# A change to a kernel

A Trainium2 kernel in Tile for eight cores. Each change is traced through the code before it is run; then its result is given, and at the end why.

## The reference

~~~python
import numpy as np
import jax
import jax.numpy as jnp
def _softmax(x, axis=-1):
    return jax.nn.softmax(x, axis=axis)
def _gelu(x):
    return jax.nn.gelu(x, approximate=True)
def _silu(x):
    return jax.nn.silu(x)
def _sigmoid(x):
    return jax.nn.sigmoid(x)
def _layernorm(x, axis=-1, eps=1e-05):
    m = jnp.mean(x, axis=axis, keepdims=True)
    v = jnp.var(x, axis=axis, keepdims=True)
    return (x - m) / jnp.sqrt(v + eps)
def _scatter_add(tgt, idx, src, axis=0):
    return tgt.at[idx].add(src)
def _segment_sum(src, seg, n):
    return jax.ops.segment_sum(src, seg, n)
kernel_name = 'mk_recurrent_d1_jaxref_r8_319757'
def setup_float32(seed: int=0):
    np.random.seed(seed)
    _w = jnp.asarray
    def _L0_attn_setup():
        import jax, jax.numpy as jnp
        import numpy as np
        D_MODEL = 128
        N_SCALES = 2
        R_MIN, R_MAX = (0.9, 0.999)
        TH_MIN, TH_MAX = (0.01, 1.0)
        B, S, D_IN = (4, 512, 128)
        D_PER = D_MODEL // N_SCALES
        def _scan_op(q_i, q_j):
            a_i, b_i = q_i
            a_j, b_j = q_j
            return (a_i * a_j, a_j * b_i + b_j)
        key = jax.random.key(0)
        ks = jax.random.split(key, 16)
        scale = 1.0 / np.sqrt(D_IN)
        inp = {'x': jax.random.normal(ks[0], (B, S, D_IN), jnp.float32)}
        k = 1
        for i in range(N_SCALES):
            inp[f'W_re{i}'] = jax.random.normal(ks[k], (D_IN, D_PER), jnp.float32) * scale
            k += 1
            inp[f'b_re{i}'] = jnp.zeros((D_PER,), jnp.float32)
            inp[f'W_im{i}'] = jax.random.normal(ks[k], (D_IN, D_PER), jnp.float32) * scale
            k += 1
            inp[f'b_im{i}'] = jnp.zeros((D_PER,), jnp.float32)
        inp['W_gate'] = jax.random.normal(ks[k], (D_MODEL, D_MODEL), jnp.float32) * (1.0 / np.sqrt(D_MODEL))
        inp['b_gate'] = jnp.zeros((D_MODEL,), jnp.float32)
        return inp
    _L0_attn_in = _L0_attn_setup()
    def _L0_ffn_setup():
        import jax, jax.numpy as jnp
        import numpy as np
        B, T, D = (1, 128, 128)
        E, S, H = (8, 2, 512)
        key = jax.random.key(0)
        kx, kg, k1, k2, k3 = jax.random.split(key, 5)
        X = jax.random.normal(kx, (B, T, D), jnp.float32)
        Wg = jax.random.normal(kg, (D, E), jnp.float32) * 0.02
        bg = jnp.zeros((E,), jnp.float32)
        W1 = jax.random.normal(k1, (E, D, H), jnp.float32) * 0.02
        W3 = jax.random.normal(k3, (E, D, H), jnp.float32) * 0.02
        W2 = jax.random.normal(k2, (E, H, D), jnp.float32) * 0.02
        return {'X': X, 'Wg': Wg, 'bg': bg, 'W1': W1, 'W2': W2, 'W3': W3}
    _L0_ffn_in = _L0_ffn_setup()
    _d = {'L0_attn_x': _L0_attn_in['x'], 'L0_attn_W_re0': _L0_attn_in['W_re0'], 'L0_attn_b_re0': _L0_attn_in['b_re0'], 'L0_attn_W_im0': _L0_attn_in['W_im0'], 'L0_attn_b_im0': _L0_attn_in['b_im0'], 'L0_attn_W_re1': _L0_attn_in['W_re1'], 'L0_attn_b_re1': _L0_attn_in['b_re1'], 'L0_attn_W_im1': _L0_attn_in['W_im1'], 'L0_attn_b_im1': _L0_attn_in['b_im1'], 'L0_attn_W_gate': _L0_attn_in['W_gate'], 'L0_attn_b_gate': _L0_attn_in['b_gate'], 'L0_ffn_Wg': _L0_ffn_in['Wg'], 'L0_ffn_bg': _L0_ffn_in['bg'], 'L0_ffn_W1': _L0_ffn_in['W1'], 'L0_ffn_W2': _L0_ffn_in['W2'], 'L0_ffn_W3': _L0_ffn_in['W3']}
    _x0 = _d['L0_attn_x']
    _d['L0_attn_x'] = jax.random.normal(jax.random.fold_in(jax.random.key(0), 1), (16, 256, 128), dtype=_x0.dtype)
    del _x0
    return _d
def reference_float32(L0_attn_x, L0_attn_W_re0, L0_attn_b_re0, L0_attn_W_im0, L0_attn_b_im0, L0_attn_W_re1, L0_attn_b_re1, L0_attn_W_im1, L0_attn_b_im1, L0_attn_W_gate, L0_attn_b_gate, L0_ffn_Wg, L0_ffn_bg, L0_ffn_W1, L0_ffn_W2, L0_ffn_W3):
    def _L0_attn_ref(x, W_re0, b_re0, W_im0, b_im0, W_re1, b_re1, W_im1, b_im1, W_gate, b_gate):
        import jax, jax.numpy as jnp
        import numpy as np
        D_MODEL = 128
        N_SCALES = 2
        R_MIN, R_MAX = (0.9, 0.999)
        TH_MIN, TH_MAX = (0.01, 1.0)
        B, S, D_IN = (4, 512, 128)
        D_PER = D_MODEL // N_SCALES
        def _scan_op(q_i, q_j):
            a_i, b_i = q_i
            a_j, b_j = q_j
            return (a_i * a_j, a_j * b_i + b_j)
        r_vals = np.linspace(R_MAX, R_MIN, N_SCALES)
        th_vals = np.linspace(TH_MIN, TH_MAX, N_SCALES)
        Ws = [(W_re0, b_re0, W_im0, b_im0), (W_re1, b_re1, W_im1, b_im1)]
        h_scales = []
        for i in range(N_SCALES):
            r = float(r_vals[i])
            theta = float(th_vals[i])
            a_c = np.complex64(r * np.exp(1j * theta))
            W_re, b_re, W_im, b_im = Ws[i]
            b = (x @ W_re + b_re + 1j * (x @ W_im + b_im)).astype(jnp.complex64) * (1.0 - r)
            a = jnp.full(b.shape, a_c, dtype=jnp.complex64)
            _, h = jax.lax.associative_scan(_scan_op, (a, b), axis=1)
            h_scales.append(h.real)
        h = jnp.concatenate(h_scales, axis=-1)
        gate = jax.nn.sigmoid(h @ W_gate + b_gate)
        return gate * h
    def _L0_ffn_ref(X, Wg, bg, W1, W2, W3):
        import jax, jax.numpy as jnp
        import numpy as np
        B, T, D = (1, 128, 128)
        E, S, H = (8, 2, 512)
        logits = jnp.einsum('btd,de->bte', X, Wg) + bg
        topv, topi = jax.lax.top_k(logits, S)
        w = jax.nn.softmax(topv, axis=-1)
        xs = X[:, :, None, :] * w[..., None]
        out = X
        for e in range(E):
            h = jax.nn.silu(jnp.einsum('btsd,dh->btsh', xs, W1[e])) * jnp.einsum('btsd,dh->btsh', xs, W3[e])
            y = jnp.einsum('btsh,hd->btsd', h, W2[e])
            mask = (topi == e)[..., None]
            out = out + jnp.where(mask, y, 0.0).sum(axis=2)
        return out
    x = L0_attn_x
    xn = _layernorm(x, axis=-1)
    s = _L0_attn_ref(xn, L0_attn_W_re0, L0_attn_b_re0, L0_attn_W_im0, L0_attn_b_im0, L0_attn_W_re1, L0_attn_b_re1, L0_attn_W_im1, L0_attn_b_im1, L0_attn_W_gate, L0_attn_b_gate)
    g = _silu(_L0_ffn_ref(xn, L0_ffn_Wg, L0_ffn_bg, L0_ffn_W1, L0_ffn_W2, L0_ffn_W3))
    x = x + s * g
    return x
_drawn_inputs = setup_float32
def setup_float32(seed=0):
    import zlib
    import numpy as np
    out = dict(_drawn_inputs(seed))
    spreads = {'L0_attn_b_re0': (0.0, 0.8),
     'L0_attn_b_im0': (0.0, 0.8),
     'L0_attn_b_re1': (0.0, 0.8),
     'L0_attn_b_im1': (0.0, 0.8),
     'L0_attn_b_gate': (0.0, 0.8),
     'L0_ffn_bg': (0.0, 0.8)}
    factors = {'L0_attn_W_re0': 8.0,
     'L0_attn_W_im0': 8.0,
     'L0_attn_W_gate': 8.0,
     'L0_ffn_Wg': 8.0,
     'L0_ffn_W1': 8.0,
     'L0_ffn_W2': 8.0,
     'L0_ffn_W3': 8.0}
    for name, (base, spread) in spreads.items():
        noise = np.random.default_rng([zlib.crc32(name.encode()), seed]).standard_normal(out[name].shape)
        drawn = base * np.exp(spread * noise) if base else spread * noise
        out[name] = jnp.asarray(drawn.astype(out[name].dtype))
    for name, factor in factors.items():
        out[name] = (out[name] * factor).astype(out[name].dtype)
    return out
def setup_inputs():
    return {k: jnp.asarray(v).astype(jnp.bfloat16) for k, v in setup_float32(0).items()}
def reference(**inputs):
    out = reference_float32(**{k: v.astype(jnp.float32) for k, v in inputs.items()})
    return jax.tree.map(lambda v: v.astype(jnp.bfloat16), out)
~~~

## The kernel

This version passes the check below.

~~~python
import ml_dtypes
import numpy as np
from concourse import bass, dve_ops, mybir
from concourse.libnrt import (
    PhysicalAddress,
    get_dma_mask_from_physical,
    logical_to_physical_core_id,
)
AF = mybir.ActivationFunctionType
OP = mybir.AluOpType
AX = mybir.AxisListType
BF = mybir.dt.bfloat16
F16 = mybir.dt.float16
F32 = mybir.dt.float32
I32 = mybir.dt.int32
U16 = mybir.dt.uint16
ET = mybir.EngineType
E, D, H = 8, 128, 512
CAP = 256
PADC = 264
BIG = 3.38e38
RND16 = 1.5 * 2.0 ** 27
R_SC = (0.999, 0.9)
TH_SC = (0.01, 1.0)
GRP = ((0, 2), (2, 4), (4, 6), (6, 8))
def input_shard_spec():
    return {"L0_attn_x": (("core_a", "core_b", "hbm"), None, None)}
def _scan_consts():
    p = np.arange(128)
    out = np.zeros((128, 4, 3, 128))
    for s in range(2):
        r, th = R_SC[s], TH_SC[s]
        for i, d in enumerate((-1, 0, 1)):
            k = 2 * (p[None, :] - p[:, None]) + d
            mag = np.where(k >= 0, 0.5 * (1 - r) * r ** np.maximum(k, 0), 0.0)
            out[:, 2 * s, i] = mag * np.cos(th * k)
            out[:, 2 * s + 1, i] = -mag * np.sin(th * k)
    return out.reshape(128, -1).astype(ml_dtypes.bfloat16)
def kernel(tc, ins, outs):
    nc = tc.nc
    out = outs[0]
    P = "L0_attn_"
    x = ins[P + "x"]
    tt_d = nc.inline_tensor(_scan_consts(), name="k_scan")
    pe, act, dve, pool, sp = nc.tensor, nc.scalar, nc.vector, nc.gpsimd, nc.sync
    with (
        tc.sbuf_pool(name="sb", bufs=1) as sb,
        tc.sbuf_pool(name="wk", bufs=5) as wk,
        tc.psum_pool(name="psa", bufs=2) as psA,
        tc.psum_pool(name="psb", bufs=3) as psB,
        tc.psum_pool(name="psy", bufs=1) as psY,
        tc.psum_pool(name="psx", bufs=1) as psX,
    ):
        x_sb = sb.tile([128, 4, 128], BF, name="x_sb")
        recv = [sb.tile([128, 8, 256], BF, name=f"recv{h}") for h in range(2)]
        ctx = tc.manual_schedule(engines={ET.PE, ET.Activation, ET.DVE, ET.Pool})
        ctx.__enter__()
        zero = sb.tile([128, 512], BF, name="zero")
        dve.memset(zero[:], 0.0)
        dif_i = sb.tile([128, 128], I32, name="dif_i")
        pool.iota(dif_i[:], [[1, 128]], base=0, channel_multiplier=-1)
        tie = sb.tile([128, 4, E], I32, name="tie")
        pool.iota(tie[:], [[0, 4], [-1, E]], base=7, channel_multiplier=0)
        e2_i = sb.tile([128, 4, E], I32, name="e2_i")
        pool.iota(e2_i[:], [[0, 4], [2, E]], base=0, channel_multiplier=0)
        eb_i = sb.tile([128, 16], I32, name="eb_i")
        pool.iota(eb_i[:], [[0, 2], [256, E]], base=0, channel_multiplier=0)
        val_i = sb.tile([128, 8], I32, name="val_i")
        pool.iota(val_i[:], [[256, 2], [0, 2], [128, 2]], base=0, channel_multiplier=1)
        it_i = sb.tile([128, 128], I32, name="it_i")
        pool.iota(it_i[:], [[0, 8], [1, 16]], base=0, channel_multiplier=0)
        col_i = sb.tile([128, 128], I32, name="col_i")
        pool.iota(col_i[:], [[16, 128]], base=0, channel_multiplier=0)
        blk_i = sb.tile([128, 8], I32, name="blk_i")
        pool.iota(blk_i[:], [[-16, 8]], base=0, channel_multiplier=1)
        eye = sb.tile([128, 128], BF, name="eye")
        dve.tensor_scalar(eye[:], dif_i[:], 0.0, None, OP.is_equal)
        cen = sb.tile([128, 128], BF, name="cen")
        dve.tensor_scalar(cen[:], dif_i[:], 0.0, 1.0 / 128, OP.is_equal, OP.subtract)
        low = sb.tile([128, 128], BF, name="low")
        dve.tensor_scalar(low[:], dif_i[:], 0.0, None, OP.is_gt)
        one = sb.tile([128, 128], BF, name="one")
        dve.memset(one[:], 1.0)
        eb = sb.tile([128, 4 * E], BF, name="eb")
        dve.tensor_copy(eb[:], e2_i[:].rearrange("p a b -> p (a b)"))
        m75 = sb.tile([128, 4 * E], BF, name="m75")
        dve.memset(m75[:], -7.5 / 128)
        eb75 = sb.tile([128, 16], F32, name="eb75")
        dve.tensor_scalar(eb75[:], eb_i[:], 7.5, None, OP.subtract)
        val = sb.tile([128, 8], F32, name="val")
        dve.tensor_copy(val[:], val_i[:])
        it16 = sb.tile([128, 128], F16, name="it16")
        dve.tensor_scalar(it16[:], it_i[:], 7.5, None, OP.subtract)
        col16 = sb.tile([128, 128], F16, name="col16")
        dve.tensor_copy(col16[:], col_i[:])
        blk_f = sb.tile([128, 8], I32, name="blk_f")
        dve.tensor_scalar(blk_f[:], blk_i[:], 4, None, OP.arith_shift_right)
        sel_i = sb.tile([128, 128], I32, name="sel_i")
        dve.tensor_scalar(sel_i[:], dif_i[:], 15, None, OP.bitwise_and)
        blk = sb.tile([128, 8], F32, name="blk")
        dve.tensor_scalar(blk[:], blk_f[:], 0.0, None, OP.is_equal)
        sel = sb.tile([128, 128], F16, name="sel")
        dve.tensor_scalar(sel[:], sel_i[:], 0.0, None, OP.is_equal)
        eye, cen, low, one = eye[:], cen[:], low[:], one[:]
        it16, col16 = it16[:], col16[:]
        with tc.collective(
            replica_groups=[list(range(8))], shared_outs=[r[:] for r in recv], sems=2
        ) as cc:
            sp.dma_start(
                out=x_sb[:].rearrange("p (b c) d -> p b (c d)", c=2),
                in_=x.rearrange("b (p c) d -> p b (c d)", c=2),
            )
            act.preload_act_table_set("sqrt_and_others")
            wg = sb.tile([128, E], BF, name="wg")
            act.dma_start(out=wg[:], in_=ins["L0_ffn_Wg"][:, :])
            bg = sb.tile([128, E], BF, name="bg")
            act.dma_start(out=bg[:], in_=ins["L0_ffn_bg"][:].partition_broadcast(128))
            wb = sb.tile([128, 4, 64], BF, name="wb")
            bb = sb.tile([128, 4, 64], BF, name="bb")
            pool.memset(bb[:], 0.0)
            names = ("re0", "im0", "re1", "im1")
            for i, nm in enumerate(names):
                pool.dma_start(out=wb[:, i, :], in_=ins[P + "W_" + nm][:, :])
            w1 = sb.tile([128, E, H], BF, name="w1")
            w3 = sb.tile([128, E, H], BF, name="w3")
            w2 = sb.tile([128, E, 4, D], BF, name="w2")
            W1, W3 = (ins["L0_ffn_" + k].rearrange("e d h -> d e h") for k in ("W1", "W3"))
            W2 = ins["L0_ffn_W2"].rearrange("e (p j) d -> p e j d", j=4)
            tt = sb.tile([128, 4, 384], BF, name="tt")
            wgate = sb.tile([128, 128], BF, name="wgate")
            bgate = sb.tile([128, 128], BF, name="bgate")
            pool.memset(bgate[:], 0.0)
            def load_w(lo, hi):
                sl = slice(lo, hi)
                sp.dma_start(out=w1[:, sl], in_=W1[:, sl])
                sp.dma_start(out=w3[:, sl], in_=W3[:, sl])
                sp.dma_start(out=w2[:, sl], in_=W2[:, sl])
            load_w(0, 1)
            load_w(1, 2)
            load_w(2, 4)
            for i, nm in enumerate(names):
                sp.dma_start(out=bb[0:1, i, :], in_=ins[P + "b_" + nm][:].unsqueeze(0))
            load_w(4, 6)
            load_w(6, 8)
            sp.dma_start(out=tt[:].rearrange("p a b -> p (a b)"), in_=tt_d[:, :])
            sp.dma_start(out=wgate[:], in_=ins[P + "W_gate"][:, :])
            sp.dma_start(out=bgate[0:1], in_=ins[P + "b_gate"][:].unsqueeze(0))
            rpe = [pe.shape_register(i) for i in range(16)]
            ract = [[act.shape_register(2 * i + k) for k in range(2)] for i in range(16)]
            rdve = [[dve.shape_register(2 * i + k) for k in range(2)] for i in range(16)]
            kpe = [pe.to_reg(1)]
            kact = [act.to_reg(v) for v in (1, 2, CAP, PADC)]
            kdve = [dve.to_reg(v) for v in (1, 2, CAP, PADC)]
            why = "counts of at most 256 tokens and their prefix sums, by construction"
            def load(row, eng, mx, mn):
                return nc.values_load_multi_w_load_instructions(
                    row[0:1, :], engines=(eng,), min_val=mn, max_val=mx,
                    skip_runtime_bounds_check_because=why)[1]
            def shapes(eng, regs, k, cnt, lo_, hi_):
                for i in range(lo_, hi_, 2):
                    eng.move_shape(regs[i] + regs[i + 1],
                                   [[(k[0], cnt[j]), (s, k[1]), (k[0], k[0]), (k[0], k[0])]
                                    for j in (i, i + 1) for s in k[2:]])
            eps = sb.tile([128, 1], F32, name="eps")
            dve.memset(eps[:], 1e-5)
            idx = [sb.tile([128, 4, 34], U16, name=f"idx{b}") for b in range(2)]
            idy = [sb.tile([128, 34], U16, name=f"idy{b}") for b in range(2)]
            yall = [sb.tile([128, 768], BF, name=f"yall{b}") for b in range(2)]
            y_ps = [psY.tile([128, 512], F32, name=f"y_ps{k}") for k in range(2)]
            def warm(n_):
                for k in range(n_):
                    pe.matmul(y_ps[k % 2][:], zero[:, 0:128], zero[:])
            warm(4)
            rst = sb.tile([128, 2, E], F32, name="rst")
            pool.memset(rst[:], 1.0)
            pool.memset(rst[:, :, 0:1], 0.0)
            for b in range(2):
                pool.memset(idx[b][:, :, 32:34], 0)
                pool.memset(idy[b][:, 32:34], 0)
            pool.memset(yall[0][:], 0.0)
            ps_xt = psB.tile([128, 512], BF, name="ps_xt", tag="B")
            for c in range(4):
                pe.transpose(ps_xt[:, c * 128:(c + 1) * 128], x_sb[:, c, :], eye)
            ps_wg = psB.tile([128, E], F32, name="ps_wg", tag="B")
            pe.matmul(ps_wg[:], cen, wg[:])
            xt = sb.tile([128, 512], BF, name="xt")
            warm(2)
            for i in range(2):
                act.copy(xt[:, i * 256:(i + 1) * 256], ps_xt[:, i * 256:(i + 1) * 256])
            st = sb.tile([128, 4, 6], F32, name="st")
            mv = sb.tile([128, 4, 2], F32, name="mv")
            wghl = sb.tile([128, 2, E], BF, name="wghl")
            for c in range(3):
                dve.bn_stats(st[:, c, :], x_sb[:, c, :])
            dve.tensor_copy(wghl[:, 0, :], ps_wg[:])
            dve.bn_stats(st[:, 3, :], x_sb[:, 3, :])
            dve.tensor_tensor(wghl[:, 1, :], ps_wg[:], wghl[:, 0, :], OP.subtract)
            for c in range(4):
                dve.bn_aggr(mv[:, c, :], st[:, c, :])
            ps_l = psB.tile([128, 4, E], F32, name="ps_l", tag="B")
            for c in range(4):
                for k in range(2):
                    pe.matmul(ps_l[:, c, :], xt[:, c * 128:(c + 1) * 128], wghl[:, k, :],
                              start=(k == 0), stop=(k == 1))
            sd = sb.tile([128, 4, 1], F32, name="sd")
            act.activation(sd[:], mv[:, :, 1:2], AF.Sqrt, bias=eps[:])
            act.preload_act_table_set("silu_and_others")
            rstd = sb.tile([128, 4, 1], F32, name="rstd")
            dve.reciprocal(rstd[:], sd[:])
            nmr = sb.tile([128, 2], F32, name="nmr")
            xn = sb.tile([128, 4, 128], BF, name="xn")
            for c in range(2):
                pool.tensor_scalar(xn[:, c, :], x_sb[:, c, :], mv[:, c, 0:1], rstd[:, c, :],
                                   OP.subtract, OP.mult)
            l0 = sb.tile([128, 4, E], F32, name="l0")
            dve.tensor_tensor(l0[:], ps_l[:], rstd[:].to_broadcast([128, 4, E]), OP.mult)
            dve.scalar_tensor_tensor(nmr[:], mv[:, 2:4, 0], -1.0, rstd[:, 2:4, 0], OP.mult, OP.mult)
            for c in range(2, 4):
                act.activation(xn[:, c, :], x_sb[:, c, :], AF.Identity, bias=nmr[:, c - 2:c - 1],
                               scale=rstd[:, c, :])
            l1 = sb.tile([128, 4, E], F32, name="l1")
            dve.tensor_tensor(l1[:], l0[:], bg[:].unsqueeze(1).to_broadcast([128, 4, E]), OP.add)
            lg = sb.tile([128, 4, E], F32, name="lg")
            dve.scalar_tensor_tensor(lg[:].bitcast(I32), l1[:].bitcast(I32), -8, tie[:],
                                     OP.bitwise_and, OP.bitwise_or)
            m8 = sb.tile([128, 4, 8], F32, name="m8")
            for c in range(4):
                dve.max(m8[:, c, :], lg[:, c, :])
            mk = sb.tile([128, 4, E], BF, name="mk")
            dve.tensor_tensor(mk[:], lg[:], m8[:, :, 1:2].to_broadcast([128, 4, E]), OP.is_ge)
            ps_r = psB.tile([128, 4, E], F32, name="ps_r", tag="B")
            warm(5)
            pe.matmul(ps_r[:].rearrange("p c e -> p (c e)"), one, eb[:], start=True, stop=False)
            pe.matmul(ps_r[:].rearrange("p c e -> p (c e)"), one, m75[:], start=False, stop=False)
            pe.matmul(ps_r[:].rearrange("p c e -> p (c e)"), low,
                      mk[:].rearrange("p c e -> p (c e)"), start=False, stop=False)
            mk4 = mk[:].rearrange("p (b c) e -> p b c e", c=2)
            pe.matmul(ps_r[:].rearrange("p (b c) e -> p b c e", c=2)[:, :, 1, :], one,
                      mk4[:, :, 0, :], start=False, stop=True)
            ps_c = psB.tile([128, 2, E], F32, name="ps_c", tag="B")
            for c in range(2):
                pe.matmul(ps_c[:], one, mk4[:, :, c, :], start=(c == 0), stop=(c == 1))
            warm(1)
            dm = sb.tile([128, 4], F32, name="dm")
            dve.tensor_tensor(dm[:], m8[:, :, 0], m8[:, :, 1], OP.subtract)
            th = sb.tile([128, 4], F32, name="th")
            act.activation(th[:], dm[:], AF.Tanh, scale=0.5)
            oh = sb.tile([128, 2, 4, E], BF, name="oh")
            dve.tensor_tensor(
                oh[:], lg[:].unsqueeze(1).to_broadcast([128, 2, 4, E]),
                m8[:, :, 0:2].rearrange("p q k -> p k q").unsqueeze(3).to_broadcast([128, 2, 4, E]),
                OP.is_equal)
            pr = sb.tile([128, 2, 4, E], F32, name="pr")
            dve.tensor_tensor(pr[:], oh[:], ps_r[:].unsqueeze(1).to_broadcast([128, 2, 4, E]), OP.mult)
            nrow = sb.tile([1, 16], U16, name="nrow")
            dve.tensor_scalar(nrow[:], ps_c[0:1].rearrange("p b e -> p (b e)"), 1.0, None, OP.max)
            pos = sb.tile([128, 8], F32, name="pos")
            dve.tensor_reduce(pos[:], pr[:].rearrange("p k q e -> p (k q) e"), AX.X, OP.add)
            wt = sb.tile([128, 2, 4], F32, name="wt")
            dve.tensor_scalar(wt[:, 0, :], th[:], 0.5, 0.5, OP.mult, OP.add)
            hi = sb.tile([128, 8], F32, name="hi")
            dve.tensor_scalar(hi[:], pos[:], RND16, RND16, OP.add, OP.subtract)
            dve.tensor_scalar(wt[:, 1, :], th[:], -0.5, 0.5, OP.mult, OP.add)
            lo = sb.tile([128, 8], F32, name="lo")
            dve.tensor_tensor(lo[:], pos[:], hi[:], OP.subtract)
            av = sb.tile([128, 8, 128], F16, name="av")
            ob = sb.tile([128, 8, 128], F16, name="ob")
            obc = sb.tile([128, 2, 2, 32], F16, name="obc")
            xw = sb.tile([128, 2, 4, 128], BF, name="xw")
            xwt = [sb.tile([128, 512], BF, name=f"xwt{b}") for b in range(2)]
            xs = [[sb.tile([128, 516], BF, name=f"xs{b}{g}") for g in range(4)] for b in range(2)]
            def weigh(b, eng, c, k):
                q = 2 * b + c
                if eng is act:
                    act.activation(xw[:, k, q, :], xn[:, q, :], AF.Copy, scale=wt[:, k, q:q + 1])
                else:
                    eng.tensor_scalar(xw[:, k, q, :], xn[:, q, :], wt[:, k, q:q + 1], None, OP.mult)
            def weigh_t(b, pool_=psX, tag="X"):
                ps = pool_.tile([128, 2, 2, 128], BF, name="ps_xw", tag=tag)
                for c in range(2):
                    for k in range(2):
                        pe.transpose(ps[:, k, c, :], xw[:, k, 2 * b + c, :], eye)
                return ps
            KC = ((0, 0), (0, 1), (1, 0), (1, 1))
            def kq(b, k, c):
                return k * 4 + 2 * b + c
            def put(b, lo_, hi_, ps):
                dve.tensor_copy(idx[b][:, lo_:hi_, 0:32], ps[:].rearrange("p (g w) -> p g w", w=32))
            def index_a(b, sel_=KC):
                for k, c in sel_:
                    q = kq(b, k, c)
                    dve.tensor_scalar(av[:, q, :], it16, lo[:, q:q + 1], None, OP.is_equal)
            def index_b(b, lo_, hi_, sel_=KC):
                cs_ = slice(lo_ * 32, hi_ * 32)
                for k, c in sel_:
                    q = kq(b, k, c)
                    dve.tensor_scalar(ob[:, q, cs_], col16[:, cs_], hi[:, q:q + 1], val[:, q:q + 1],
                                      OP.is_equal, OP.mult)
            def index_m(b, lo_, hi_):
                ps = psX.tile([128, (hi_ - lo_) * 32], F32, name="ps_i", tag="X")
                cs_ = slice(lo_ * 32, hi_ * 32)
                for n_, (k, c) in enumerate(KC):
                    q = kq(b, k, c)
                    pe.matmul(ps[:], av[:, q, :], ob[:, q, cs_], start=(n_ == 0), stop=(n_ == 3))
                return ps
            def gather(b, lo_, hi_):
                for g in range(lo_, hi_):
                    pool.indirect_copy(xs[b][g][:], xwt[b][:], idx[b][:, g, 0:33], True)
            obq = obc[:].rearrange("p k c w -> p (k c) w")
            q0 = lambda t: t[:].rearrange("p (k b c) -> p k b c", k=2, b=2)[:, :, 0, :]
            dve.tensor_tensor(obc[:], col16[:, 0:32].unsqueeze(1).unsqueeze(1).to_broadcast([128, 2, 2, 32]),
                              q0(hi).unsqueeze(3).to_broadcast([128, 2, 2, 32]), OP.is_equal)
            weigh(0, pool, 0, 1)
            weigh(0, act, 0, 0)
            weigh(0, act, 1, 0)
            weigh(0, act, 1, 1)
            weigh(1, pool, 0, 0)
            weigh(1, pool, 0, 1)
            index_a(0)
            dve.tensor_tensor(obc[:], obc[:], q0(val).unsqueeze(3).to_broadcast([128, 2, 2, 32]), OP.mult)
            ndve = load(nrow, ET.DVE, CAP, 1)
            shapes(dve, rdve, kdve, ndve, 0, 2)
            ps_xn = psB.tile([128, 512], BF, name="ps_xn", tag="B")
            for c in range(4):
                pe.transpose(ps_xn[:, c * 128:(c + 1) * 128], xn[:, c, :], eye)
            xnt = sb.tile([128, 512], BF, name="xnt")
            warm(1)
            ps_xw0 = weigh_t(0, psA, "A")
            xv = lambda b, k: xwt[b][:].rearrange("p (k c) -> p k c", k=2)[:, k, :]
            act.copy(xv(0, 0), ps_xw0[:, 0].rearrange("p c w -> p (c w)"))
            ps_i0 = psB.tile([128, 32], F32, name="ps_i", tag="B")
            for n_, (k, c) in enumerate(KC):
                pe.matmul(ps_i0[:], av[:, kq(0, k, c), :], obq[:, n_, :], start=(n_ == 0), stop=(n_ == 3))
            put(0, 0, 1, ps_i0)
            dve.tensor_copy(xv(0, 1), ps_xw0[:, 1].rearrange("p c w -> p (c w)"))
            gather(0, 0, 1)
            weigh(1, act, 1, 0)
            weigh(1, act, 1, 1)
            npe = load(nrow, ET.PE, CAP, 1)
            for i in range(0, 16, 4):
                pe.move_shape(rpe[i:i + 4], [[(kpe[0], npe[j])] + [(kpe[0], kpe[0])] * 3 for j in range(i, i + 4)])
            nact = load(nrow, ET.Activation, CAP, 1)
            shapes(act, ract, kact, nact, 0, 4)
            act.copy(xnt[:], ps_xn[:])
            index_b(0, 1, 4)
            bt = sb.tile([128, 4, 256], BF, name="bt")
            ps_bt = {}
            def bt_mm(i, pool_, tag):
                ps_b = ps_bt[i] = pool_.tile([128, 2, 256], F32, name="ps_b", tag=tag)
                for cc_ in range(2):
                    c = 2 * i + cc_
                    pe.matmul(ps_b[:, cc_, :], xnt[:, c * 128:(c + 1) * 128],
                              wb[:].rearrange("p a b -> p (a b)"), start=True, stop=False)
                    pe.matmul(ps_b[:, cc_, :], one, bb[:].rearrange("p a b -> p (a b)"),
                              start=False, stop=True)
            def bt_cp(i):
                act.copy(bt[:, 2 * i:2 * i + 2], ps_bt[i][:])
            h2 = sb.tile([128, 2, 256], BF, name="h2")
            ps_h = {}
            htok = sb.tile([128, 512], BF, name="htok")
            def conv(c_out, s):
                if c_out == 0 and s == 0:
                    ps_h[0] = psX.tile([128, 2, 2, 128], F32, name="ps_h", tag="X")
                btv = bt[:].rearrange("p (b c) w -> p b c w", c=2)
                n_ = 0
                for ri in range(2):
                    k = 2 * s + ri
                    for c in range(2):
                        blk_ = 1 - c + c_out
                        pe.matmul(ps_h[0][:, :, c_out, s * 64:(s + 1) * 64],
                                  tt[:, k, blk_ * 128:(blk_ + 1) * 128],
                                  btv[:, :, c, k * 64:(k + 1) * 64],
                                  start=(n_ == 0), stop=(n_ == 3))
                        n_ += 1
            def conv2():
                act.copy(htok[:], ps_h[0][:].rearrange("p b c d -> p (b c d)"))
            def h_t():
                ps_h[1] = psX.tile([128, 512], BF, name="ps_t", tag="X")
                for q in range(4):
                    pe.transpose(ps_h[1][:, q * 128:(q + 1) * 128], htok[:, q * 128:(q + 1) * 128], eye)
            def h_cp():
                act.copy(h2[:].rearrange("p b w -> p (b w)"), ps_h[1][:])
            hbg = sb.tile([128, 128], BF, name="hbg")
            tg = sb.tile([128, 2, 256], BF, name="tg")
            s_g = sb.tile([128, 2, 2, 128], BF, name="s_g")
            ps_g = {}
            def gate():
                ps_g[0] = psX.tile([128, 4, 128], F32, name="ps_g", tag="X")
                for q in range(4):
                    pe.matmul(ps_g[0][:, q, :], h2[:, q // 2, (q % 2) * 128:(q % 2 + 1) * 128], wgate[:],
                              start=True, stop=False)
                    pe.matmul(ps_g[0][:, q, :], one, hbg[:], start=False, stop=True)
            def gate_a():
                act.activation(tg[:].rearrange("p b w -> p (b w)"), ps_g[0][:].rearrange("p q d -> p (q d)"), AF.Tanh)
            ps_s = {}
            def gate_s():
                dve.scalar_tensor_tensor(s_g[:].rearrange("p b c d -> p (b c d)"),
                                         tg[:].rearrange("p b w -> p (b w)"), 1.0, htok[:], OP.add, OP.mult)
            dif = sb.tile([128, 2, 2, E], F32, name="dif")
            dsel = sb.tile([128, 2, 4, E], F32, name="dsel")
            dps = sb.tile([128, 8], F32, name="dps")
            cps = sb.tile([128, 8], F32, name="cps")
            cbk = sb.tile([128, 8, 8], F16, name="cbk")
            def compact(step):
                if step == -1:
                    dve.tensor_scalar(hbg[:], bgate[:], 0.5, None, OP.mult)
                elif step == 0:
                    be = lambda t: t.rearrange("p (b o e) -> p b o e", b=2, o=1).to_broadcast([128, 2, 2, E])
                    pool.tensor_tensor(dif[:], be(off[:]), be(eb75[:]), OP.subtract)
                elif step == 1:
                    pool.tensor_tensor(dsel[:], oh[:],
                                      dif[:].rearrange("p b c e -> p (b c) e").unsqueeze(1).to_broadcast([128, 2, 4, E]),
                                      OP.mult)
                elif step == 2:
                    d3 = dsel[:].rearrange("p k q e -> p (k q) e")
                    for w_ in (4, 2):
                        pool.tensor_tensor(d3[:, :, 0:w_], d3[:, :, 0:w_], d3[:, :, w_:2 * w_], OP.add)
                    pool.tensor_tensor(dps[:].unsqueeze(2), d3[:, :, 0:1], d3[:, :, 1:2], OP.add)
                elif step == 3:
                    pool.tensor_tensor(cps[:], dps[:], pos[:], OP.add)
                elif step == 4:
                    pool.tensor_tensor(cbk[:], cps[:].unsqueeze(2).to_broadcast([128, 8, 8]),
                                      blk[:].unsqueeze(1).to_broadcast([128, 8, 8]), OP.mult)
                elif step == 5:
                    ps_j = ps_s["j"] = psB.tile([128, 2, 2, 16], F32, name="ps_j", tag="B")
                    pe.matmul(ps_j[:].rearrange("p k b c -> p (k b c)"), sel[:],
                              cbk[:].rearrange("p q w -> p (q w)"))
                else:
                    ps_j = ps_s["j"]
                    for b in range(2):
                        dve.tensor_copy(idy[b][:, 0:32].rearrange("p (k c) -> p k c", k=2), ps_j[:, :, b, :])
            inc = sb.tile([128, 16], F32, name="inc")
            off = sb.tile([128, 16], F32, name="off")
            orow = sb.tile([1, 16], U16, name="orow")
            def offsets():
                dve.tensor_tensor_scan(inc[:], rst[:].rearrange("p b e -> p (b e)"),
                                       ps_c[:].rearrange("p b e -> p (b e)"), 0.0, OP.mult, OP.add)
                dve.tensor_tensor(off[:], inc[:], ps_c[:].rearrange("p b e -> p (b e)"), OP.subtract)
                dve.tensor_copy(orow[:], off[0:1, :])
            units = [(b, e) for b in range(2) for e in range(E)]
            hid = {}
            def up(i, jp):
                b, e = units[i]
                g = e // 2
                xe = xs[b][g][:, (e - GRP[g][0]) * CAP:(e - GRP[g][0] + 1) * CAP].shape_from_register(rpe[i])
                pa = psA.tile([128, 2, CAP], F32, name="pa", tag="A")
                pb = psB.tile([128, 2, CAP], F32, name="pb", tag="B")
                for w, pt in ((w1, pa), (w3, pb)):
                    we = w[:, e, :].rearrange("d (p j) -> d j p", j=4)
                    for jj in range(2):
                        pe.matmul(pt[:, jj, :].shape_from_register(rpe[i]), we[:, 2 * jp + jj, :], xe)
                sa = wk.tile([128, 2, PADC], BF, name="sa")
                act.activation(sa[:, :, 0:CAP].shape_from_register(ract[i][1]),
                               pa[:].shape_from_register(ract[i][0]), AF.Silu)
                hd = wk.tile([128, 2, PADC], BF, name="hd")
                dve.custom_op(dve_ops.TENSOR_MUL_SAT,
                              out=hd[:, :, 0:CAP].shape_from_register(rdve[i][1]),
                              in0=pb[:].shape_from_register(rdve[i][0]),
                              in1=sa[:, :, 0:CAP].shape_from_register(rdve[i][1]),
                              s0=BIG, s1=-BIG)
                hid[i, jp] = hd
            def down(i, jp):
                b, e = units[i]
                hd = hid.pop((i, jp))
                yp = y_ps[i % 2][:, 0:CAP]
                for jj in range(2):
                    j = 2 * jp + jj
                    pe.matmul(yp.shape_from_register(rpe[i]), w2[:, e, j, :],
                              hd[:, jj, 0:CAP].shape_from_register(rpe[i]),
                              start=(j == 0), stop=(j == 3))
                if jp == 1:
                    act.copy(yall[b][:, bass.ds(oact[i], CAP)], yp)
            ygs, accs, sgs = {}, {}, {}
            def fin_gather(h):
                yg = ygs[h] = sb.tile([128, 516], BF, name=f"yg{h}")
                pool.indirect_copy(yg[:], yall[h][:, 0:512], idy[h][:, 0:33], True)
            def fin_acc(h):
                yg = ygs[h]
                acc = accs[h] = psB.tile([128, 2, 128], F32, name="acc", tag="B")
                pe.matmul(acc[:], eye, xn[:, 2 * h:2 * h + 2, :], start=True, stop=False)
                for c in range(2):
                    for k in range(2):
                        o = k * 256 + c * 128
                        pe.matmul(acc[:, c, :], yg[:, o:o + 128], eye, start=False, stop=(c + k == 2))
            def fin_silu(h):
                g = sgs[h] = wk.tile([128, 2, 128], BF, name="g")
                act.activation(g[:], accs[h][:], AF.Silu)
            def fin_send(h):
                g = sgs[h]
                sg = wk.tile([128, 2, 128], BF, name="sg")
                dve.tensor_tensor(sg[:], g[:], s_g[:, h], OP.mult)
                mine = sb.tile([128, 256], BF, name=f"mine{h}")
                dve.tensor_tensor(mine[:].rearrange("p (c d) -> p c d", c=2), sg[:],
                                  x_sb[:, 2 * h:2 * h + 2, :], OP.add)
                rows = out[:, :, :].rearrange("(r h) (p c) d -> h p r (c d)", h=2, c=2)[h]
                for arm in tc.SwitchCoreId([ET.Pool, ET.SP], n=256):
                    me = arm.logical % 8
                    base = arm.logical - me
                    ph = int(arm) % 128
                    if me == 0:
                        tot = 0
                        for r in range(1, 8):
                            src = logical_to_physical_core_id(base + r, arm.node_id_4, trn_type="TRN2")
                            tot += bin(get_dma_mask_from_physical(src, ph)).count("1")
                        cc.wait_entry_barrier(synchronizes=[recv[h][:]])
                        cc.wait_inc(cc.sems[h], tot, acquire=[recv[h][:]])
                        sp.dma_start(out=rows[:, 0, :], in_=mine[:])
                        sp.dma_start(out=rows[:, 1:, :], in_=recv[h][:, 1:, :])
                    else:
                        dst = logical_to_physical_core_id(base, arm.node_id_4, trn_type="TRN2")
                        pa = PhysicalAddress.from_phys(dst, node_id=arm.node_id_4)
                        cc.remote_dma(recv[h][:, me, :], mine[:], remote_sem=cc.sems[h],
                                      pid=pa.pnc, routing_id=pa.rid,
                                      dma_engine_mask=get_dma_mask_from_physical(ph, dst))
            tmp = {}
            def sh(eng, i):
                shapes(*((act, ract, kact, nact) if eng is act else (dve, rdve, kdve, ndve)), i, i + 2)
            def xw1_t():
                tmp["xw1"] = weigh_t(1, psB, "B")
            def xw1_cp():
                act.copy(xwt[1][:], tmp["xw1"][:].rearrange("p k c w -> p (k c w)"))
            def idx_m():
                tmp["i1"] = index_m(1, 0, 4)
            def idx_put():
                put(1, 0, 4, tmp["i1"])
                gather(1, 0, 1)
                for st_ in range(5):
                    compact(st_)
                gather(1, 1, 4)
            pre = {
                1: lambda: (xw1_cp(), sh(dve, 2)),
                2: lambda: sh(act, 4),
                3: lambda: sh(dve, 4),
                4: lambda: sh(act, 6),
                5: lambda: sh(dve, 6),
                6: lambda: sh(act, 8),
                7: lambda: (idx_put(), sh(dve, 8)),
                8: lambda: sh(act, 10),
                9: lambda: (bt_cp(0), sh(dve, 10)),
                10: lambda: sh(act, 12),
                11: lambda: (bt_cp(1), sh(dve, 12)),
                12: lambda: sh(act, 14),
                13: lambda: sh(dve, 14),
                16: lambda: (conv2(), compact(6)),
                18: lambda: (h_cp(), compact(-1)),
                20: lambda: gate_a(),
                21: lambda: gate_s(),
                22: lambda: fin_silu(0),
                23: lambda: fin_send(0),
            }
            post = {
                0: lambda: index_a(1, KC[2:3]),
                1: lambda: index_a(1, KC[3:]),
                2: lambda: index_b(1, 0, 4, KC[:1]),
                3: lambda: index_b(1, 0, 4, KC[1:2]),
                4: lambda: index_b(1, 0, 4, KC[2:3]),
                5: lambda: index_b(1, 0, 4, KC[3:]),
                6: lambda: idx_m(),
                8: lambda: bt_mm(0, psX, "X"),
                10: lambda: bt_mm(1, psX, "X"),
                12: lambda: conv(0, 0),
                13: lambda: conv(0, 1),
                14: lambda: (conv(1, 0), compact(5)),
                15: lambda: conv(1, 1),
                17: lambda: h_t(),
                19: lambda: (gate(), fin_gather(0)),
                21: lambda: fin_acc(0),
            }
            warm(2)
            xw1_t()
            tmp["i0"] = index_m(0, 1, 4)
            index_a(1, KC[:2])
            put(0, 1, 4, tmp["i0"])
            offsets()
            gather(0, 1, 4)
            halves = [(i, jp) for i in range(len(units)) for jp in range(2)]
            LAG = 3
            for t in range(len(halves) + LAG):
                if t < len(halves):
                    i, jp = halves[t]
                    pre.get(t, lambda: None)()
                    up(i, jp)
                    post.get(t, lambda: None)()
                if t == 2:
                    oact = load(orow, ET.Activation, 512, 0)
                if t >= LAG:
                    down(*halves[t - LAG])
            fin_gather(1)
            fin_acc(1)
            fin_silu(1)
            fin_send(1)
            ctx.__exit__(None, None, None)
~~~

## The check

Each version is built for the chip and then run in the instruction-level simulator with its race detector on. The run must end, and the outputs must be finite and agree with the reference within bounds. A version can fail by a data race, a semaphore race, a deadlock, NaN or inf, wrong values, a read of memory that it has not written, or a refusal by the build. The simulator fills memory that was never written with NaN and refuses most reads of bytes that still belong to an earlier tile. Tile gives a tile its slot at its first write; tiles of one tag take their slots in the order in which the code first writes them, while other ready work may be reordered; a deadlock over slots is found when the kernel is built.

## Change 1, to the kernel above

~~~diff
--- before.py
+++ after.py
@@ -17,11 +17,11 @@
 ET = mybir.EngineType
 E, D, H = 8, 128, 512
 CAP = 256
-PADC = 264
 BIG = 3.38e38
 RND16 = 1.5 * 2.0 ** 27
 R_SC = (0.999, 0.9)
 TH_SC = (0.01, 1.0)
+PADC = 264
 GRP = ((0, 2), (2, 4), (4, 6), (6, 8))
 def input_shard_spec():
     return {"L0_attn_x": (("core_a", "core_b", "hbm"), None, None)}
@@ -146,10 +146,11 @@
             sp.dma_start(out=wgate[:], in_=ins[P + "W_gate"][:, :])
             sp.dma_start(out=bgate[0:1], in_=ins[P + "b_gate"][:].unsqueeze(0))
             rpe = [pe.shape_register(i) for i in range(16)]
-            ract = [[act.shape_register(2 * i + k) for k in range(2)] for i in range(16)]
+            ract = [[act.shape_register(2 * (i % 8) + k) for k in range(2)] for i in range(16)]
+            ryo = [[act.shape_register(16 + 2 * (i % 8) + k) for k in range(2)] for i in range(16)]
             rdve = [[dve.shape_register(2 * i + k) for k in range(2)] for i in range(16)]
             kpe = [pe.to_reg(1)]
-            kact = [act.to_reg(v) for v in (1, 2, CAP, PADC)]
+            kact = [act.to_reg(v) for v in (1, 2, CAP, PADC, 0)]
             kdve = [dve.to_reg(v) for v in (1, 2, CAP, PADC)]
             why = "counts of at most 256 tokens and their prefix sums, by construction"
             def load(row, eng, mx, mn):
@@ -160,12 +161,18 @@
                 for i in range(lo_, hi_, 2):
                     eng.move_shape(regs[i] + regs[i + 1],
                                    [[(k[0], cnt[j]), (s, k[1]), (k[0], k[0]), (k[0], k[0])]
-                                    for j in (i, i + 1) for s in k[2:]])
+                                    for j in (i, i + 1) for s in k[2:4]])
+            def shapes_y(lo_, hi_):
+                k = kact
+                for i in range(lo_, hi_, 2):
+                    act.move_shape(ryo[i] + ryo[i + 1],
+                                   [[(k[0], nact[j]), (st_, k[1]), (k[0], k[0]), (k[0], k[0])]
+                                    for j in (i, i + 1) for st_ in (k[4], oact[j])])
             eps = sb.tile([128, 1], F32, name="eps")
             dve.memset(eps[:], 1e-5)
             idx = [sb.tile([128, 4, 34], U16, name=f"idx{b}") for b in range(2)]
             idy = [sb.tile([128, 34], U16, name=f"idy{b}") for b in range(2)]
-            yall = [sb.tile([128, 768], BF, name=f"yall{b}") for b in range(2)]
+            yall = [sb.tile([128, 1024], BF, name=f"yall{b}") for b in range(2)]
             y_ps = [psY.tile([128, 512], F32, name=f"y_ps{k}") for k in range(2)]
             def warm(n_):
                 for k in range(n_):
@@ -319,7 +326,7 @@
             index_a(0)
             dve.tensor_tensor(obc[:], obc[:], q0(val).unsqueeze(3).to_broadcast([128, 2, 2, 32]), OP.mult)
             ndve = load(nrow, ET.DVE, CAP, 1)
-            shapes(dve, rdve, kdve, ndve, 0, 2)
+            shapes(dve, rdve, kdve, ndve, 0, 4)
             ps_xn = psB.tile([128, 512], BF, name="ps_xn", tag="B")
             for c in range(4):
                 pe.transpose(ps_xn[:, c * 128:(c + 1) * 128], xn[:, c, :], eye)
@@ -345,14 +352,14 @@
             index_b(0, 1, 4)
             bt = sb.tile([128, 4, 256], BF, name="bt")
             ps_bt = {}
-            def bt_mm(i, pool_, tag):
-                ps_b = ps_bt[i] = pool_.tile([128, 2, 256], F32, name="ps_b", tag=tag)
-                for cc_ in range(2):
-                    c = 2 * i + cc_
-                    pe.matmul(ps_b[:, cc_, :], xnt[:, c * 128:(c + 1) * 128],
-                              wb[:].rearrange("p a b -> p (a b)"), start=True, stop=False)
-                    pe.matmul(ps_b[:, cc_, :], one, bb[:].rearrange("p a b -> p (a b)"),
-                              start=False, stop=True)
+            def bt_mm(i, cc_):
+                if cc_ == 0:
+                    ps_bt[i] = psX.tile([128, 2, 256], F32, name="ps_b", tag="X")
+                c = 2 * i + cc_
+                pe.matmul(ps_bt[i][:, cc_, :], xnt[:, c * 128:(c + 1) * 128],
+                          wb[:].rearrange("p a b -> p (a b)"), start=True, stop=False)
+                pe.matmul(ps_bt[i][:, cc_, :], one, bb[:].rearrange("p a b -> p (a b)"),
+                          start=False, stop=True)
             def bt_cp(i):
                 act.copy(bt[:, 2 * i:2 * i + 2], ps_bt[i][:])
             h2 = sb.tile([128, 2, 256], BF, name="h2")
@@ -384,18 +391,19 @@
             tg = sb.tile([128, 2, 256], BF, name="tg")
             s_g = sb.tile([128, 2, 2, 128], BF, name="s_g")
             ps_g = {}
-            def gate():
-                ps_g[0] = psX.tile([128, 4, 128], F32, name="ps_g", tag="X")
-                for q in range(4):
+            def gate(b):
+                if b == 0:
+                    ps_g[0] = psX.tile([128, 4, 128], F32, name="ps_g", tag="X")
+                for q in (2 * b, 2 * b + 1):
                     pe.matmul(ps_g[0][:, q, :], h2[:, q // 2, (q % 2) * 128:(q % 2 + 1) * 128], wgate[:],
                               start=True, stop=False)
                     pe.matmul(ps_g[0][:, q, :], one, hbg[:], start=False, stop=True)
             def gate_a():
                 act.activation(tg[:].rearrange("p b w -> p (b w)"), ps_g[0][:].rearrange("p q d -> p (q d)"), AF.Tanh)
             ps_s = {}
-            def gate_s():
-                dve.scalar_tensor_tensor(s_g[:].rearrange("p b c d -> p (b c d)"),
-                                         tg[:].rearrange("p b w -> p (b w)"), 1.0, htok[:], OP.add, OP.mult)
+            def gate_s(b):
+                dve.scalar_tensor_tensor(s_g[:, b].rearrange("p c d -> p (c d)"), tg[:, b, :], 1.0,
+                                         htok[:, b * 256:(b + 1) * 256], OP.add, OP.mult)
             dif = sb.tile([128, 2, 2, E], F32, name="dif")
             dsel = sb.tile([128, 2, 4, E], F32, name="dsel")
             dps = sb.tile([128, 8], F32, name="dps")
@@ -436,7 +444,7 @@
                 dve.tensor_tensor_scan(inc[:], rst[:].rearrange("p b e -> p (b e)"),
                                        ps_c[:].rearrange("p b e -> p (b e)"), 0.0, OP.mult, OP.add)
                 dve.tensor_tensor(off[:], inc[:], ps_c[:].rearrange("p b e -> p (b e)"), OP.subtract)
-                dve.tensor_copy(orow[:], off[0:1, :])
+                dve.tensor_scalar(orow[:], off[0:1, :], float(CAP), None, OP.add)
             units = [(b, e) for b in range(2) for e in range(E)]
             hid = {}
             def up(i, jp):
@@ -469,11 +477,17 @@
                               hd[:, jj, 0:CAP].shape_from_register(rpe[i]),
                               start=(j == 0), stop=(j == 3))
                 if jp == 1:
-                    act.copy(yall[b][:, bass.ds(oact[i], CAP)], yp)
+                    ready.append(i)
+            ready = []
+            def evac():
+                while ready:
+                    i = ready.pop(0)
+                    act.activation(yall[units[i][0]][:].shape_from_register(ryo[i][1]),
+                                   y_ps[i % 2][:].unsqueeze(1).to_broadcast([128, 2, 512]).shape_from_register(ryo[i][0]), AF.Copy)
             ygs, accs, sgs = {}, {}, {}
             def fin_gather(h):
                 yg = ygs[h] = sb.tile([128, 516], BF, name=f"yg{h}")
-                pool.indirect_copy(yg[:], yall[h][:, 0:512], idy[h][:, 0:33], True)
+                pool.indirect_copy(yg[:], yall[h][:, CAP:CAP + 512], idy[h][:, 0:33], True)
             def fin_acc(h):
                 yg = ygs[h]
                 acc = accs[h] = psB.tile([128, 2, 128], F32, name="acc", tag="B")
@@ -514,7 +528,7 @@
                                       dma_engine_mask=get_dma_mask_from_physical(ph, dst))
             tmp = {}
             def sh(eng, i):
-                shapes(*((act, ract, kact, nact) if eng is act else (dve, rdve, kdve, ndve)), i, i + 2)
+                shapes(*((act, ract, kact, nact) if eng is act else (dve, rdve, kdve, ndve)), i, i + 4)
             def xw1_t():
                 tmp["xw1"] = weigh_t(1, psB, "B")
             def xw1_cp():
@@ -528,25 +542,25 @@
                     compact(st_)
                 gather(1, 1, 4)
             pre = {
-                1: lambda: (xw1_cp(), sh(dve, 2)),
-                2: lambda: sh(act, 4),
+                1: lambda: xw1_cp(),
                 3: lambda: sh(dve, 4),
-                4: lambda: sh(act, 6),
-                5: lambda: sh(dve, 6),
-                6: lambda: sh(act, 8),
-                7: lambda: (idx_put(), sh(dve, 8)),
-                8: lambda: sh(act, 10),
-                9: lambda: (bt_cp(0), sh(dve, 10)),
-                10: lambda: sh(act, 12),
-                11: lambda: (bt_cp(1), sh(dve, 12)),
-                12: lambda: sh(act, 14),
-                13: lambda: sh(dve, 14),
-                16: lambda: (conv2(), compact(6)),
-                18: lambda: (h_cp(), compact(-1)),
-                20: lambda: gate_a(),
-                21: lambda: gate_s(),
-                22: lambda: fin_silu(0),
-                23: lambda: fin_send(0),
+                4: lambda: sh(act, 4),
+                5: lambda: shapes_y(4, 8),
+                9: lambda: (idx_put(), sh(dve, 8)),
+                10: lambda: sh(act, 8),
+                12: lambda: bt_cp(0),
+                13: lambda: shapes_y(8, 12),
+                14: lambda: sh(dve, 12),
+                15: lambda: bt_cp(1),
+                16: lambda: sh(act, 12),
+                18: lambda: compact(6),
+                19: lambda: shapes_y(12, 16),
+                20: lambda: conv2(),
+                22: lambda: (h_cp(), compact(-1)),
+                25: lambda: gate_a(),
+                26: lambda: gate_s(0),
+                27: lambda: (fin_silu(0), gate_s(1)),
+                28: lambda: fin_send(0),
             }
             post = {
                 0: lambda: index_a(1, KC[2:3]),
@@ -555,16 +569,19 @@
                 3: lambda: index_b(1, 0, 4, KC[1:2]),
                 4: lambda: index_b(1, 0, 4, KC[2:3]),
                 5: lambda: index_b(1, 0, 4, KC[3:]),
-                6: lambda: idx_m(),
-                8: lambda: bt_mm(0, psX, "X"),
-                10: lambda: bt_mm(1, psX, "X"),
-                12: lambda: conv(0, 0),
-                13: lambda: conv(0, 1),
-                14: lambda: (conv(1, 0), compact(5)),
-                15: lambda: conv(1, 1),
-                17: lambda: h_t(),
-                19: lambda: (gate(), fin_gather(0)),
-                21: lambda: fin_acc(0),
+                8: lambda: idx_m(),
+                10: lambda: bt_mm(0, 0),
+                11: lambda: bt_mm(0, 1),
+                13: lambda: bt_mm(1, 0),
+                14: lambda: bt_mm(1, 1),
+                15: lambda: conv(0, 0),
+                16: lambda: (conv(0, 1), compact(5)),
+                17: lambda: conv(1, 0),
+                18: lambda: conv(1, 1),
+                20: lambda: (h_t(), fin_gather(0)),
+                23: lambda: gate(0),
+                24: lambda: gate(1),
+                25: lambda: fin_acc(0),
             }
             warm(2)
             xw1_t()
@@ -582,9 +599,12 @@
                     up(i, jp)
                     post.get(t, lambda: None)()
                 if t == 2:
-                    oact = load(orow, ET.Activation, 512, 0)
+                    oact = load(orow, ET.Activation, 768, 256)
+                    shapes_y(0, 4)
+                evac()
                 if t >= LAG:
                     down(*halves[t - LAG])
+            evac()
             fin_gather(1)
             fin_acc(1)
             fin_silu(1)
~~~

### Trace

1. Hunks in order.
- `PADC` moves two lines down.
- `ract` folds to `2 * (i % 8) + k`. A new `ryo` takes activation shape registers 16 to 31. `kact` gains a 0.
- `shapes` uses `k[2:4]`, and `shapes_y` is new. `yall` grows to 1024 columns.
- The initial DVE shapes cover 0 to 3.
- `bt_mm`, `gate` and `gate_s` are split into halves.
- `orow` becomes offset + 256.
- `down` only appends to `ready`; the new `evac` copies from `y_ps`.
- `fin_gather` reads columns 256 to 767.
- `sh` covers four units; the `pre` and `post` tables are rewritten.
- The `oact` bounds become 256 to 768, followed by `shapes_y(0, 4)`. `evac()` runs before `down`, and once more after the loop.

2. `PADC = 264` is still module level and set before `kernel` is called. `k[2:4]` keeps CAP and PADC for both engines, so the added 0 does not reach `shapes`. `nact` and `oact` are closure names, assigned before `shapes_y` first runs at t == 2. `ready = []` is bound before any `down` call. The names close.

3. What does the new evacuation write? For unit i the input shape is (step 1, count n), (step 0, count 2). The output shape is (step 1, count n), (step `oact`, count 2). The same n columns therefore land at column 0 and at column 256 + off. Since n ≤ 256 ≤ `oact`, the two copies do not overlap. The largest address is 768 + 256 = 1024, inside `yall`. Static element counts are 2 × 512 and 1024. ScalarE may read PSUM and write bf16 to SBUF, so the operands are legal.

4. Are columns 256 to 767 all written under correct shapes? `mk` takes scores at or above the second maximum, and `tie` puts distinct low bits in each expert's score, so 256 tokens give 512 assignments per batch. The offsets are prefix sums and run to 512. A count of 0 becomes n = 1 and leaves one stray column, which the next expert overwrites or which falls at 768, outside the gather. Covered, provided each unit uses its own shape.

5. Folded `ract`: which units share registers? i and i + 8 do. `up(i)` uses them at t = 2i and 2i + 1. `sh(act, 8)` at t = 10 overwrites units 0 to 3, last used at t = 7. `sh(act, 12)` at t = 16 runs before that trip's `up` and overwrites units 4 to 7, last used at t = 15. First uses follow at t = 16 and t = 24. Clean in program order.

6. Folded `ryo`: the same question, with the lag added. Unit i ends at half 2i + 1, so `down(i, 1)` runs at t = 2i + 4. In each trip `evac()` stands before `down`, so unit i is evacuated at t = 2i + 5.
- Units 0 to 3 are evacuated at t = 5, 7, 9, 11. `shapes_y(8, 12)` at t = 13 overwrites their registers afterwards. Good.
- Units 4 to 7 are evacuated at t = 13, 15, 17, 19. `shapes_y(12, 16)` sits at `pre` entry 19.
- In trip 19 the order is `pre.get(t, ...)()`, `up`, `post`, then `evac()`.

Unit 15 maps to 16 + 2 × (15 % 8) = 30 and 31, and unit 7 maps to the same 30 and 31.

7. Could unit 7 have left `ready` before the overwrite? At t = 18 `evac()` runs first with `ready` empty, then `down(*halves[15])`, which is (7, 1), appends 7. The next `evac()` is in trip 19, after `shapes_y(12, 16)` has put `nact[15]` and `oact[15]` in registers 30 and 31. Both are activation-queue instructions in a manual schedule, so program order makes unit 7's copy use unit 15's shape on every schedule.

8. What does that copy do? Unit 7 is batch 0, expert 7; unit 15 is batch 1, expert 7. The copy takes n15 columns of `y_ps[1]` and puts them at 256 + off15 of `yall[0]`.
- If n15 < n7, columns from 256 + off7 up to 256 + off15 keep the zeros of `pool.memset(yall[0][:], 0.0)`, and the rest are shifted to other tokens.
- If n15 > n7, the copy starts earlier, overwrites expert 6's tail, and takes stale columns of `y_ps[1]`. `warm` and earlier units wrote those columns in the same tile.

Both cases are finite, initialised and owned, so neither NaN nor a refused read arises. The two counts come from different batches on each of eight cores; equality on all of them is not credible.

9. Does it reach the output? `fin_gather(0)` at t = 20 reads `yall[0]` through `idy[0]`, `fin_acc(0)` adds it to xn, and silu and `s_g` multiply it into `mine0`. Every batch-0 token routed to expert 7 takes another token's row or zero. The FFN weights are scaled by 8, so that term is not negligible beside xn.

10. Does something fail earlier? The psX order: `ps_i` at t = 8 is read at 9. `ps_b` 0 is begun at 10 and read at 12. `ps_b` 1 is begun at 13 and read at 15. `ps_h` is begun at 15 and read at 20, before `h_t` in that trip. `ps_t` is read at 22, and `ps_g`, begun at 23, is read at 25. Every read precedes the next first write, so there is no slot cycle.

11. Tag B has three slots. `ps_j` at 16 is read by `compact(6)` at 18, and its slot is wanted by `pb` of 19 or later. `acc` at 25 is read at 27, and its slot is wanted by `pb` of 28 or later. Both hold.

12. Split accumulation: the PSUM page says a starting matmul clears the has_written bits of the bank in the quadrants it writes, not the data. Each `bt_mm`, `conv` and `gate` group stops before the next in its bank starts, so finished data stay intact.

13. Other order: `h_cp` and `compact(-1)` at 22 precede `gate(0)` at 23. `gate_a` at 25 precedes both `gate_s` calls (26 and 27), which precede `fin_send(0)` at 28. `y_ps` reuse: unit i + 2 starts at t = 2i + 7, after the evacuation at 2i + 5. DVE shapes at 3, 9 and 14 precede units 4, 8 and 12.

14. Space grows by 1 KiB per partition, far from the limit. Activation holds one more constant register; the register count is not in the printed lines and the Trainium skill does not say.

15. Weighing: the overwrite of shape registers 30 and 31 at t = 19 is certain from program order and yields finite wrong rows in batch 0. No earlier build fault, race or stall was found. The forecast is wrong values; what is left for a pass is a loose tolerance.

Verdict before the run: it gives wrong values (chance of passing: 4 in 100).

### Result

The version gave wrong values.

~~~text
AssertionError: relative error 5.977205e-02 > 2e-2
assert 0.05977204768597826 < 0.02
~~~

## Trying a fix

Steps 6 to 8 found this fault: `shapes_y(12, 16)` in `pre` entry 19 rewrites registers 30 and 31 before `evac()` copies unit 7. The misplaced rows explain the relative error 5.977205e-02 against the bound 2e-2. The rewrite has to follow that copy and precede unit 12's, at t = 29.

~~~diff
--- before.py
+++ after.py
@@ -555,6 +555,6 @@
                 16: lambda: sh(act, 12),
                 18: lambda: compact(6),
-                19: lambda: shapes_y(12, 16),
                 20: lambda: conv2(),
+                21: lambda: shapes_y(12, 16),
                 22: lambda: (h_cp(), compact(-1)),
                 25: lambda: gate_a(),
~~~

At t = 21 unit 7 has been copied at t = 19. Units 8 to 11 keep registers 16 to 23, and units 12 to 15 are copied from t = 29 to t = 35, the last by the `evac()` after the loop. No tile, register or byte is added. The activation order of `conv2` and `h_cp` stays. A second numerical slip hidden by the first is the remaining risk; the recount of the other shape and slot uses shows none. Chance of passing: 93 in 100.

The patched version passed the check.

The run passed and confirms that the misplaced refill was the only fault the check met; the patched version was not run on a chip. The patch cures the fault: unit 7 is copied with its own shape before registers 30 and 31 are refilled. The folded registers, the second copy and the split halves all stay, and no ordering is added. The code shows no other refill that comes too early.

## Why change 1 failed

The deciding rule comes from the code: a shape register may be refilled only after the last instruction that uses its old shape, here `evac()` at t = 2i + 5, and in each trip `pre` runs before `evac()`. The kernel before the change had no `ryo`; it addressed each unit's copy by its own `oact[i]`. A chip would be harmed too, since the instruction order itself selects the wrong shape (not run on a chip).

The trace in hindsight. The forecast was right, and by the real cause. Steps 6 and 7 decided it. One detail of step 1 is false: the diff moves `PADC` down past four lines (`BIG`, `RND16`, `R_SC`, `TH_SC`), not two; nothing rests on it, since the name is still bound before `kernel` is called. The recount holds: unit 6 is evacuated at t = 17, so of units 4 to 7 unit 7 alone is hit; units 0 to 3 end at t = 11, before the refill at 13.

Step 8's unequal counts were an inference from the data; the failure and the pass after one moved call bear it out. Step 14 left the activation register count open; the patched version, with the same registers, built and passed, which settles that doubt for the build and the simulator.

To carry over. When a change folds per-unit shape registers onto fewer, or delays the instruction that uses them, work out the trip of the last use of each register's old shape, with the order inside the trip, and compare it with the trip of the refill, above all for the last unit of each refilled group.
